# A change to a kernel

A Trainium2 kernel in raw Bass. Each change is traced through the code before it is run; then its result is given, and at the end why.

## The inputs

From the reference program:

~~~python
kernel_name = 'mk_xattn_ffn_d1_seqx_r8_70d7e3'
~~~

The reference program's inputs, by name, type and shape:

~~~text
x: float32 [128, 64, 128]
ctx_1024: float32 [128, 64, 128]
L0_xattn_W_diff: float32 [128, 128]
L0_xattn_b_diff: float32 [128]
L0_xattn_ln_g: float32 [128]
L0_xattn_ln_b: float32 [128]
L0_xattn_W1: float32 [512, 128]
L0_xattn_b1: float32 [512]
L0_xattn_W2: float32 [128, 512]
L0_xattn_b2: float32 [128]
L0_ffn_weight: float32 [128, 128]
L0_ffn_bias: float32 [128]
~~~

## The kernel

This version passes the check below. Parts that the changes do not touch are left out, as marked.

~~~python
from contextlib import ExitStack
import concourse.bass as bass
from concourse import mybir
F32 = mybir.dt.float32
F32R = mybir.dt.float32r
BF16 = mybir.dt.bfloat16
F16 = mybir.dt.float16
F8 = mybir.dt.float8e4
ALU = mybir.AluOpType
ACT = mybir.ActivationFunctionType
AX = mybir.AxisListType
P = 128
LN_EPS = 1e-5
PROB_EPS = 1e-8
TANH_GAIN, TANH_SHIFT = 0.499, 0.5
E4M3FN_MAX = 448.0
E4M3_SAFE = 128.0
class Piece:
    def __init__(self, n, at, g):
        self.n, self.at, self.g, self.buf, self.live = n, at, g, n % 2, True
NO_PIECE = Piece(-1, 0, 0)
NO_PIECE.live = False
def pieces_of(sizes):
    return [Piece(n, sum(sizes[:n]), g) for n, g in enumerate(sizes)]
def wait(eng, sem, count):
    if count <= 0:
        return
    eng.wait_ge(sem, count)
def is_piece(k, n):
    return k.live and k.n == n
def run_steps(pieces, last_lag, step):
    for n in range(len(pieces) + last_lag):
        step(lambda lag, n=n: pieces[n - lag] if 0 <= n - lag < len(pieces) else NO_PIECE)
def xattn_ffn_kernel(nc, x, ctx_in, W_diff, b_diff, ln_g, ln_b, W1, b1, W2, b2, Wf, bf, out):
    B, S, D = x.shape
    HID = W1.shape[0]
    HB = HID // P
    assert D == P and 2 * S == P
    T = B * S // P
    G = 4
    C = G * D
    NC = T // G
    chunks = pieces_of([G] * NC)
    pairs = pieces_of([G] * (NC - 1) + [2] * 2)
    pieces = pieces_of([G] * (NC - 1) + [2] * 2)
    NA, NP = len(pairs), len(pieces)
    EPW = 256
    x_d = x.rearrange("b s d -> (b s) d").rearrange("(t p) d -> p t d", p=P)
    ctx_d = ctx_in.rearrange("b s d -> (b s) d").rearrange("(t p) d -> p t d", p=P)
    out_d = out.rearrange("b s d -> (b s) d").rearrange("(t p) d -> p t d", p=P)
    EARLY = 10
    NORMS = NC - 2
    BF_HERE = NP - 2
    XQ_HERE = NP - 3
    with ExitStack() as ctx:
        def sb(name, shape, dt=F32):
            return ctx.enter_context(nc.sbuf_tensor(name, shape, dt))
        def sem(name):
            return ctx.enter_context(nc.semaphore(name))
        bank = [ctx.enter_context(nc.psum_tensor(f"bank{i}", [P, 512], F32)) for i in range(8)]
        X = sb("X", [P, T * D])
        TQK = sb("TQK", [P, 2 * T * D])
        TQ = TQK[:, 0:T * D]
        TK = TQK[:, T * D:2 * T * D]
        F = sb("F", [P, T * D])
        PV = sb("PV", [P, T * (D + 1)])
        SUM = sb("SUM", [P, 2 * T])
        SUMQ, SUMK = SUM[:, 0:T], SUM[:, T:2 * T]
        NORM = sb("NORM", [P, 2 * T])
        RNORM = sb("RNORM", [P, 2 * T])
        GAINQ = sb("GAINQ", [P, T])
        GAINK = sb("GAINK", [P, T])
        HALFK = sb("HALFK", [P, T])
        SHIFT = sb("SHIFT", [P, T])
        NRATIO = sb("NRATIO", [P, T])
        LRATIO = sb("LRATIO", [P, T])
        VARF = NRATIO
        RSTDF = HALFK
        ident = sb("ident", [P, P])
        half_c = sb("half_c", [P, 1])
        pow_c = sb("pow_c", [P, T - EARLY * G])
        eps_c = sb("eps_c", [P, T - EARLY * G])
        WdT = sb("WdT", [P, D])
        W1h = sb("W1h", [P, HID], F32R)
        W1l = sb("W1l", [P, HID], F32R)
        b1c = sb("b1c", [P, HB])
        b1_raw = sb("b1_raw", [P, HB])
        W2T = sb("W2T", [P, HB * D])
# ... lines 89 to 103 left out
        diff_c, dT_c = q_c, vT_c
# ... lines 105 to 116 left out
        orstd = sb("orstd", [P, 2 * G])
        hid_c = TQ[:, 0:2 * HB * C]
        h_c = (E_c[:, C:2 * C], q_c[:, C:2 * C])
        xq_c = ctx_c[:, 0:C // 2].bitcast(F8)
        xqT_c = ctx_c[:, C:2 * C].bitcast(BF16)
        xq16_c = LN_c[:, 3 * C:4 * C].bitcast(BF16)
        r16_c = LN_c[:, 2 * C:3 * C].bitcast(F16)
        Wd_raw = E_c[:, 0:D]
        W1_raw, W1u = LN_c[:, 2 * C:2 * C + HB * D], LN_c[:, 3 * C:3 * C + HID]
        W2_raw = lT_c[:, 0:HID]
        wq = [SUM[:, :], NORM[:, :], RNORM[:, :]]
        centre = E_c[:, D:2 * D]
        sel_raw = E_c[:, 2 * D:3 * D]
        VT_B, P_B = (bank[0], bank[7]), (bank[1], bank[2], bank[6])
        D_B, L_B, S_B, EP_B = bank[2], bank[3], (bank[4], bank[7]), (bank[5], bank[6], bank[1])
        M1_B, M2_B, HT_B, XQ_B, FF_B = (bank[2], bank[3], bank[7]), (bank[4], bank[1]), bank[0], bank[5], bank[6]
        def chunk(t, k):
            return t[:, k.at * D:(k.at + k.g) * D]
        def buf(t, k, width=C):
            return t[:, k.buf * width:k.buf * width + k.g * width // G]
        def tile(t, k, i):
            return t[:, k.buf * C + i * D:k.buf * C + (i + 1) * D]
        def hid(k, j):
            return hid_c[:, (k.buf * HB + j) * C:(k.buf * HB + j) * C + k.g * D]
        def m1_bank(k, j):
            return M1_B[(HB * k.n + j) % 3][:, 0:k.g * D]
        def ep_bank(k, i):
            return EP_B[(k.at + i) // 2 % 3]
        def tanh_both(k):
            return TQK[:, :].rearrange("p (s c) -> p s c", s=2)[:, :, k.at * D:(k.at + k.g) * D]
        def ln_both(k):
            return LN_c[:, :].rearrange("p (b s c) -> p b s c", b=2, s=2)[:, k.buf, :, 0:k.g * D]
        def ln_tile(side, k, i):
            at = (2 * k.buf + side) * C + i * D
            return LN_c[:, at:at + D]
        def tiles(ap):
            return ap.rearrange("p (t d) -> p t d", d=D)
        def of_tiles(t, k):
            return t[:, k.at:k.at + k.g]
        def per_tile(t, k, i):
            return t[:, k.at + i:k.at + i + 1]
        def all_tile(t, k, i, width=D):
            return t[:, (k.at + i) * width:(k.at + i + 1) * width]
        def over_tiles(row, g=G):
            return row.unsqueeze(1).broadcast_to([P, g, D])
        def over_features(col, g):
            return col.unsqueeze(2).broadcast_to([P, g, D])
        def pv_chunk(k):
            w = D + 1
            return PV[:, k.at * w:(k.at + k.g) * w].rearrange("p (t w) -> p t w", w=w)[:, :, 0:D]
# ... lines 167 to 181 left out
        x_bn, x_halves, x_terms = sem("x_bn"), sem("x_halves"), sem("x_terms")
        x_var, x_rstd, xb_ready = sem("x_var"), sem("x_rstd"), sem("xb_ready")
        q_ready, pb_ps, pq_ready = sem("q_ready"), sem("pb_ps"), sem("pq_ready")
        tanh_k, tanh_q = sem("tanh_k"), sem("tanh_q")
        vT_ps, vT_sb, P_ps, P_sb = sem("vT_ps"), sem("vT_sb"), sem("P_ps"), sem("P_sb")
        norm_step, halfk_ready, norms, lratio = sem("norm_step"), sem("halfk_ready"), sem("norms"), sem("lratio")
        kpart, ln_ready, diff_ready, lr_ready = sem("kpart"), sem("ln_ready"), sem("diff_ready"), sem("lr_ready")
        dT_ps, dT_sb, lT_ps, lT_sb = sem("dT_ps"), sem("dT_sb"), sem("lT_ps"), sem("lT_sb")
        s_ps, e_ready, ep_ps, rden, f_half = sem("s_ps"), sem("e_ready"), sem("ep_ps"), sem("rden"), sem("f_half")
        fvar_ready, feps_ready = sem("fvar_ready"), sem("feps_ready")
        h_ready, hT_ps, hi_ready, lo_ready = sem("h_ready"), sem("hT_ps"), sem("hi_ready"), sem("lo_ready")
        m1_ps, gelu_ready, m2_ps, o_ready = sem("m1_ps"), sem("gelu_ready"), sem("m2_ps"), sem("o_ready")
        fln_ready, frstd, ovar_ready, oeps_ready, orstd_ready = (
            sem("fln_ready"), sem("frstd"), sem("ovar_ready"), sem("oeps_ready"), sem("orstd_ready"))
        xn_ready, x1_ready, x1_bn, x1_halves, x1_terms, x1_var, x1_rstd = (
            sem("xn_ready"), sem("x1_ready"), sem("x1_bn"), sem("x1_halves"), sem("x1_terms"), sem("x1_var"),
# ... lines 198 to 202 left out
        CONSTS = 8
        W_AT = 6
        block = ctx.enter_context(nc.Block())
        @block.sync
        def _(sp):
            def load(k):
                wait(sp, tanh_k, k.n - 1)
                wait(sp, vT_ps, k.n - 1)
                sp.dma_start(tiles(buf(ctx_c, k)), ctx_d[:, k.at:k.at + k.g]).then_inc(ctx_sem[k.buf], 16)
                wait(sp, x_var, k.n - 1)
                sp.dma_start(tiles(chunk(X, k)), x_d[:, k.at:k.at + k.g]).then_inc(x_in[k.buf], 16)
            for k in chunks[0:5]:
                load(k)
            sp.dma_start(W1_raw.rearrange("p (j d) -> p j d", d=D),
                         W1.rearrange("(j p) d -> p j d", p=P)).then_inc(w_in, 16)
            load(chunks[5])
            sp.dma_start(W2_raw, W2).then_inc(w_in, 16)
            load(chunks[6])
            sp.dma_start(g_col[:, :], ln_g.unsqueeze(1), allow_slow_non_contiguous=True).then_inc(w_in, 16)
            sp.dma_start(b_col[:, :], ln_b.unsqueeze(1), allow_slow_non_contiguous=True).then_inc(w_in, 16)
            sp.dma_start(b1_raw[:, :], b1.rearrange("(j p) -> p j", p=P),
                         allow_slow_non_contiguous=True).then_inc(w_in, 16)
            for k in chunks[7:]:
                load(k)
            for row, vec in ((b2_r, b2), (g_r, ln_g), (bf_r, bf)):
                sp.dma_start(row, vec.unsqueeze(0).broadcast_to([P, D])).then_inc(rows_in, 16)
            sp.wait_ge(bd_hl_ready, 1)
            sp.dma_start(Wf_raw, Wf).then_inc(wf_in, 16)
            def phase3(at):
                k = at(4)
                if k.live and k.n < XQ_HERE:
                    sp.wait_ge(xq16_ready, k.n + 1)
                    wait(sp, ff_ps, k.n - 1)
                    sp.dma_start_transpose(tiles(buf(xqT_c, k)), buf(xq16_c, k)).then_inc(xqT_in[k.buf], 16)
                k = at(6)
                if k.live:
                    sp.wait_ge(y_ready, k.n + 1)
                    sp.dma_start(out_d[:, k.at:k.at + k.g], tiles(chunk(F, k))).then_inc(stored, 16)
            run_steps(pieces, 6, phase3)
            sp.wait_ge(stored, 16 * NP)
        @block.gpsimd
        def _(pool):
            pool.memset(ident[:, :], 0.0).then_inc(consts, 1)
            pool.wait_ge(consts, 1)
            pool.affine_select(out=ident[:, :], in_=ident[:, :], compare_op=ALU.not_equal, fill=1.0,
                               base=0, pattern=[[-1, P]], channel_multiplier=1).then_inc(consts, 1)
            pool.memset(pow_c[:, :], -0.5).then_inc(consts, 1)
            pool.wait_ge(consts, 3)
            pool.tensor_scalar(centre, ident[:, :], -1.0 / D, None, ALU.add).then_inc(consts, 1)
            pool.memset(eps_c[:, :], LN_EPS).then_inc(consts, 1)
            pool.tensor_copy(ident8[:, :], ident[:, :], saturate=False).then_inc(consts, 1)
            pool.memset(half_c[:, :], TANH_SHIFT).then_inc(consts, 1)
            pool.memset(PV[:, :].rearrange("p (t w) -> p t w", w=D + 1)[:, :, D:D + 1], -1.0).then_inc(consts, 1)
            def phase1(at):
                k = at(0)
                if k.live:
                    pool.wait_ge(x_var, k.n + 1)
                    wait(pool, q_ready, k.n - 1)
                    pool.tensor_tensor(buf(xrstd, k, G), buf(xvar, k, G), pow_c[:, 0:k.g], ALU.pow).then_inc(x_rstd, 1)
                k = at(1)
                if k.live:
                    pool.wait_ge(q_ready, k.n + 1)
                    if is_piece(k, 0):
                        pool.wait_ge(br_in, 16)
                    pool.tensor_tensor(tiles(chunk(X, k)), tiles(chunk(X, k)), over_tiles(b_r, k.g),
                                       ALU.add).then_inc(xb_ready, 1)
            run_steps(chunks, 1, phase1)
            def phase2(at):
                k = at(0)
                if k.live:
                    wait(pool, dT_ps, k.n - 1)
                    if is_piece(k, NORMS):
                        pool.wait_ge(norms, 2)
                    for i in range(k.g):
                        last = pool.tensor_scalar(tile(diff_c, k, i), all_tile(TK, k, i), per_tile(GAINK, k, i),
                                                  per_tile(SHIFT, k, i), ALU.mult, ALU.add)
                    last.then_inc(kpart, 1)
            pool.wait_ge(norms, 1)
            run_steps(pairs, 0, phase2)
            def add_b2(k):
                pool.wait_ge(h_ready, k.n + 1)
                pool.dma_start(tiles(chunk(F, k)), over_tiles(b2_r, k.g), accum_op=ALU.add).then_inc(b2_added[k.n % 3], 16)
            pool.wait_ge(rows_ready, 1)
            add_b2(pieces[0])
            n = [0]
            def link(ins):
                n[0] += 1
                ins.then_inc(wf_step, 1)
                pool.wait_ge(wf_step, n[0])
            pool.wait_ge(wf_in, 16)
            link(pool.tensor_scalar(wq[0], Wf_raw, E4M3FN_MAX, -E4M3FN_MAX, ALU.min, ALU.max))
            link(pool.tensor_scalar(wq[1], wq[0], E4M3_SAFE, -E4M3_SAFE, ALU.min, ALU.max))
            link(pool.tensor_copy(Wf8[:, :], wq[1], saturate=False))
            link(pool.tensor_copy(wq[1], Wf8[:, :]))
# ... lines 297 to 303 left out
            link(pool.tensor_tensor(wq[2], wq[2], wq[0], ALU.mult))
            pool.tensor_tensor(wq[1], wq[1], wq[2], ALU.add).then_inc(wf_q, 1)
            def phase3(at):
                k = at(0)
                if k.live and k.n > 0:
                    add_b2(k)
                k = at(2)
                if k.live:
                    pool.wait_ge(ovar_ready, k.n + 1)
                    wait(pool, xn_ready, k.n - 1)
                    pool.tensor_tensor(buf(ovar, k, G), buf(sso, k, G), eps_c[:, 0:k.g], ALU.add).then_inc(oeps_ready, 1)
                    pool.wait_ge(oeps_ready, k.n + 1)
                    pool.tensor_tensor(buf(orstd, k, G), buf(ovar, k, G), pow_c[:, 0:k.g],
                                       ALU.pow).then_inc(orstd_ready, 1)
                k = at(4)
                if k.live and k.n < BF_HERE:
                    pool.wait_ge(xq_ready, k.n + 1)
                    pool.dma_start(tiles(chunk(F, k)), over_tiles(bf_r, k.g), accum_op=ALU.add).then_inc(bf_added[k.n % 3], 16)
                if is_piece(k, 0):
                    late = slice(EARLY * G, T)
                    pool.wait_ge(fvar_ready, NA)
                    pool.tensor_tensor(VARF[:, late], VARF[:, late], eps_c[:, :], ALU.add).then_inc(feps_ready, 1)
                    pool.wait_ge(feps_ready, 1)
                    pool.tensor_tensor(RSTDF[:, late], VARF[:, late], pow_c[:, :], ALU.pow).then_inc(frstd, 1)
                k3 = at(3)
                if k3.live:
                    pool.wait_ge(x1_var, k3.n + 1)
                    wait(pool, xq_ready, k3.n - 1)
                    pool.tensor_tensor(buf(xrstd, k3, G), buf(xvar, k3, G), pow_c[:, 0:k3.g], ALU.pow).then_inc(x1_rstd, 1)
                if k.live and k.n >= BF_HERE:
                    pool.wait_ge(xq_ready, k.n + 1)
                    pool.tensor_tensor(tiles(chunk(F, k)), tiles(chunk(F, k)), over_tiles(bf_r, k.g),
                                       ALU.add).then_inc(bf_done, 1)
            run_steps(pieces, 4, phase3)
        @block.scalar
        def _(act):
            act.dma_start(Wd_raw, W_diff).then_inc(wd_in, 16)
            act.dma_start(bd_r, b_diff.unsqueeze(0).broadcast_to([P, D])).then_inc(bd_in, 16)
            act.dma_start(b_r, ln_b.unsqueeze(0).broadcast_to([P, D])).then_inc(br_in, 16)
            act.wait_ge(wd_ps, 1)
            act.activation(WdT[:, :], bank[6][:, 0:D], ACT.Copy).then_inc(wd_sb, 1)
            def phase1(at):
                k = at(0)
                if k.live:
                    act.wait_ge(ctx_sem[k.buf], 16 * (k.n // 2 + 1))
                    for i in range(k.g):
                        last = act.activation(all_tile(TK, k, i), tile(ctx_c, k, i), ACT.Tanh,
                                              accum_out=per_tile(SUMK, k, i))
                    last.then_inc(tanh_k, 1)
                    act.wait_ge(vT_ps, k.n + 1)
# ... lines 354 to 368 left out
                if is_piece(k, W_AT + 2):
                    act.wait_ge(w1u_sb, 1)
                    act.wait_ge(w_in, 16 * 5)
                    act.activation(W1h[:, :], W1u, ACT.Identity, scale=g_col[:, 0:1]).then_inc(w_sb, 1)
            run_steps(chunks, 2, phase1)
            act.preload_act_table_set("natural_log_exp_and_others")
            def upper_half(h):
                act.wait_ge(hT_ps, h.n + 1)
                wait(act, m1_ps, HB * (h.n - 1))
                act.activation(buf(hTh, h), HT_B[:, 0:h.g * D], ACT.Copy).then_inc(hi_ready, 1)
            def gelu(m, j):
                act.wait_ge(m1_ps, HB * m.n + (j + 1))
                if j == 0:
                    wait(act, m2_ps, m.n - 1)
                act.activation(hid(m, j), m1_bank(m, j), ACT.Gelu, bias=b1c[:, j:j + 1]).then_inc(gelu_ready, 1)
            def squares(k):
                act.wait_ge(f_half, (k.at + k.g) // 2)
                for i in range(k.g):
                    last = act.activation(all_tile(TK, k, i), all_tile(F, k, i), ACT.Square,
                                          scale=float(D) ** -0.5, accum_out=per_tile(VARF, k, i))
                last.then_inc(fvar_ready, 1)
            def phase2(at):
                k = at(0)
                if k.live:
                    wait(act, lr_ready, k.n - 1)
                    wait(act, lT_ps, k.n - 1)
                    act.activation(ln_both(k), tanh_both(k), ACT.Ln, bias=half_c[:, 0:1],
                                   scale=TANH_GAIN).then_inc(ln_ready, 1)
                if is_piece(k, 0):
                    act.wait_ge(norms, 2)
                    act.activation(LRATIO[:, :], NRATIO[:, :], ACT.Ln).then_inc(lratio, 1)
                k = at(2)
                if k.live:
                    act.wait_ge(s_ps, k.n + 1)
                    wait(act, ep_ps, k.n - 1)
                    act.activation(buf(E_c, k, G * S), S_B[k.buf][:, 0:k.g * S], ACT.Exp,
                                   scale=-float(D) ** -0.5).then_inc(e_ready, 1)
                if is_piece(k, NA - 3):
                    upper_half(pieces[0])
                if is_piece(k, NA - 1):
                    act.preload_act_table_set("gelu_and_others")
                    gelu(pieces[0], 0)
                    gelu(pieces[0], 1)
                    upper_half(pieces[1])
                    squares(pairs[NA - 3])
                    gelu(pieces[0], 2)
                    squares(pairs[NA - 2])
                    gelu(pieces[0], 3)
                    squares(pairs[NA - 1])
                k = at(1)
                if k.live:
                    wait(act, s_ps, k.n - 1)
                    act.wait_ge(dT_ps, k.n + 1)
                    act.activation(buf(dT_c, k), D_B[:, 0:k.g * D], ACT.Copy).then_inc(dT_sb, 1)
                    act.wait_ge(lT_ps, k.n + 1)
                    act.activation(buf(lT_c, k), L_B[:, 0:k.g * D], ACT.Copy).then_inc(lT_sb, 1)
                k = at(3)
                if k.live and k.n < NA - 3:
                    squares(k)
                if is_piece(k, EARLY - 1):
                    cols = slice(0, EARLY * G)
                    act.wait_ge(fvar_ready, EARLY)
                    act.activation(VARF[:, cols], VARF[:, cols], ACT.Ln, bias=eps_c[:, 0:1]).then_inc(fln_ready, 1)
                    act.wait_ge(fln_ready, 1)
                    act.activation(RSTDF[:, cols], VARF[:, cols], ACT.Exp, scale=-0.5).then_inc(frstd, 1)
            act.wait_ge(w_done, 1)
            act.wait_ge(b1_ready, 1)
            act.wait_ge(sel_ready, 1)
            run_steps(pairs, 2, phase2)
            def phase3(at):
                h, m, o, c, q = at(0), at(1), at(2), at(4), at(5)
                if m.live and m.n > 0:
                    gelu(m, 0)
                    gelu(m, 1)
                if is_piece(m, 1):
                    act.wait_ge(wf_ps, 1)
                    act.activation(WfT[:, :], XQ_B[:, 0:D], ACT.Copy).then_inc(wf_sb, 1)
                if h.live and h.n > 1:
                    upper_half(h)
                if o.live:
                    act.wait_ge(o_ready, o.n + 1)
                    wait(act, oeps_ready, o.n - 1)
                    for i in range(o.g):
                        last = act.activation(all_tile(TK, o, i), all_tile(F, o, i), ACT.Square,
                                              scale=float(D) ** -0.5,
                                              accum_out=sso[:, o.buf * G + i:o.buf * G + i + 1])
                    last.then_inc(ovar_ready, 1)
                if m.live and m.n > 0:
                    gelu(m, 2)
                    gelu(m, 3)
                if c.live and c.n < XQ_HERE:
                    act.wait_ge(xq_ready, c.n + 1)
                    if c.n > 1:
                        act.wait_ge(xqT_in[c.buf], 16 * (c.n // 2))
                    act.activation(buf(xq16_c, c), buf(xq_c, c), ACT.Copy).then_inc(xq16_ready, 1)
                if q.live and q.n >= XQ_HERE:
                    act.wait_ge(xqT_ps, q.n - XQ_HERE + 1)
                    wait(act, ff_ps, q.n - 1)
                    act.activation(buf(xqT_c, q), XQ_B[:, 0:q.g * D], ACT.Copy).then_inc(xqT_sb, 1)
                if q.live:
                    act.wait_ge(ff_ps, q.n + 1)
                    wait(act, y_ready, q.n - 1)
                    act.activation(buf(r16_c, q), FF_B[:, 0:q.g * D], ACT.Copy).then_inc(r16_ready, 1)
            run_steps(pieces, 5, phase3)
        @block.vector
        def _(dve):
            def centre_row(row, steps_before):
                n = steps_before
                dve.tensor_reduce(row_mean[:, :], row, AX.X, ALU.add).then_inc(row_step, 1)
                dve.wait_ge(row_step, n + 1)
                dve.tensor_scalar(row_mean[:, :], row_mean[:, :], 1.0 / D, None, ALU.mult).then_inc(row_step, 1)
                dve.wait_ge(row_step, n + 2)
                return dve.tensor_scalar(row, row, row_mean[:, :], None, ALU.subtract)
            def split_row(row, hl, steps_before):
                n = steps_before
                dve.tensor_copy(hl, row).then_inc(hl_step, 1)
                dve.wait_ge(hl_step, n + 1)
                low = hl[S:P, :]
                return dve.tensor_tensor(low, row[S:P, :], low.bitcast(F32), ALU.subtract)
# ... lines 488 to 497 left out
            def stats_terms(k, taken, halves):
                st = xstat[:, k.buf * G * 6:(k.buf * G + k.g) * 6].rearrange("p (t s) -> p t s", s=6)
                mv = xmv[:, k.buf * G * 2:(k.buf * G + k.g) * 2].rearrange("p (t s) -> p t s", s=2)
                gap = buf(xgap, k, G)
                dve.wait_ge(taken, k.n + 1)
                dve.tensor_tensor(mv, st[:, :, 1:3], st[:, :, 4:6], ALU.add)
                dve.tensor_tensor(gap, st[:, :, 1], st[:, :, 4], ALU.subtract).then_inc(halves, 1)
            def stats_halves(k, halves, terms):
                mv = xmv[:, k.buf * G * 2:(k.buf * G + k.g) * 2].rearrange("p (t s) -> p t s", s=2)
                gap = buf(xgap, k, G)
                dve.wait_ge(halves, k.n + 1)
                dve.scalar_tensor_tensor(out=gap, in0=gap, scalar=0.25, in1=gap, op0=ALU.mult, op1=ALU.mult)
                dve.tensor_scalar(mv[:, :, 1], mv[:, :, 1], 1.0 / D, LN_EPS, ALU.mult, ALU.add)
                dve.tensor_scalar(mv[:, :, 0], mv[:, :, 0], 0.5, None, ALU.mult).then_inc(terms, 1)
            def stats_var(k, terms, done):
                mv = xmv[:, k.buf * G * 2:(k.buf * G + k.g) * 2].rearrange("p (t s) -> p t s", s=2)
                dve.wait_ge(terms, k.n + 1)
                dve.tensor_tensor(buf(xvar, k, G), buf(xgap, k, G), mv[:, :, 1], ALU.add).then_inc(done, 1)
            def take_norms(first, end, part):
                cols, n = slice(first * G, end * G), 2 * part
# ... lines 518 to 520 left out
                dve.tensor_scalar(norm, sums, TANH_GAIN, TANH_SHIFT * D + PROB_EPS,
                                  ALU.mult, ALU.add).then_inc(norm_step, 1)
                dve.wait_ge(norm_step, n + 1)
                dve.reciprocal(rnorm, norm).then_inc(norm_step, 1)
                dve.wait_ge(norm_step, n + 2)
                dve.tensor_scalar(HALFK[:, cols], rnorm[:, 1], TANH_SHIFT, None, ALU.mult).then_inc(halfk_ready, 1)
                dve.tensor_scalar(GAINK[:, cols], rnorm[:, 1], -TANH_GAIN, None, ALU.mult)
                dve.tensor_scalar(GAINQ[:, cols], rnorm[:, 0], TANH_GAIN, None, ALU.mult)
                dve.tensor_tensor(NRATIO[:, cols], norm[:, 1], rnorm[:, 0], ALU.mult)
                dve.wait_ge(halfk_ready, part + 1)
                dve.scalar_tensor_tensor(out=SHIFT[:, cols], in0=rnorm[:, 0], scalar=TANH_SHIFT, in1=HALFK[:, cols],
                                         op0=ALU.mult, op1=ALU.subtract).then_inc(norms, 1)
                dve.wait_ge(norms, part + 1)
            def phase1(at):
                s, q, r = at(0), at(1), at(3)
# ... lines 536 to 540 left out
                if r.live:
                    dve.wait_ge(tanh_q, r.n + 1)
                    dve.wait_ge(pb_ps, r.n + 1)
                    dve.tensor_tensor(chunk(F, r), P_B[r.n % 3][:, 0:r.g * D], chunk(F, r), ALU.add).then_inc(pq_ready, 1)
                if is_piece(r, W_AT):
                    dve.wait_ge(w_ps, 1)
# ... lines 547 to 549 left out
                if is_piece(q, NC - 1):
                    dve.wait_ge(w_sb, 1)
                    dve.scalar_tensor_tensor(out=W1l[:, :], in0=bank[3][:, :], scalar=g_col[:, 0:1],
                                             in1=W1h[:, :].bitcast(F32), op0=ALU.mult,
                                             op1=ALU.subtract).then_inc(w_done, 1)
                if s.live:
                    wait(dve, q_ready, s.n - 1)
# ... lines 557 to 566 left out
                if is_piece(r, NORMS - 1):
                    take_norms(0, NORMS, 0)
                    dve.wait_ge(b1_ps, 1)
                    dve.tensor_tensor(b1c[:, :], bank[5][:, 0:HB], b1_raw[:, :], ALU.add).then_inc(b1_ready, 1)
            run_steps(chunks, 3, phase1)
            take_norms(NORMS, NC, 1)
            def take_h(h):
                wait(dve, hT_ps, h.n - 1)
                dve.tensor_tensor(tiles(h_c[h.buf][:, 0:h.g * D]), tiles(chunk(F, h)), over_features(of_tiles(RSTDF, h), h.g),
                                  ALU.mult).then_inc(h_ready, 1)
            def lower_half(h):
                dve.wait_ge(hi_ready, h.n + 1)
                dve.tensor_tensor(buf(hTl, h), HT_B[:, 0:h.g * D], buf(hTh, h).bitcast(F32),
                                  ALU.subtract).then_inc(lo_ready, 1)
            def phase2(at):
                k = at(0)
                if k.live:
                    dve.wait_ge(kpart, k.n + 1)
                    for i in range(k.g):
                        last = dve.scalar_tensor_tensor(out=tile(diff_c, k, i), in0=all_tile(TQ, k, i),
                                                        scalar=per_tile(GAINQ, k, i),
                                                        in1=tile(diff_c, k, i), op0=ALU.mult, op1=ALU.add)
                    last.then_inc(diff_ready, 1)
                    dve.wait_ge(ln_ready, k.n + 1)
                    if is_piece(k, 0):
                        dve.wait_ge(lratio, 1)
                    for i in range(k.g):
                        last = dve.scalar_tensor_tensor(out=ln_tile(1, k, i), in0=ln_tile(0, k, i),
                                                        scalar=per_tile(LRATIO, k, i), in1=ln_tile(1, k, i),
                                                        op0=ALU.add, op1=ALU.subtract)
                    last.then_inc(lr_ready, 1)
                k = at(2)
                if k.live:
                    dve.wait_ge(ep_ps, k.n + 1)
                    for i in range(0, k.g, 2):
                        o = k.buf * G + i
                        last = dve.reciprocal(nrden[:, o:o + 2],
                                              ep_bank(k, i)[:, :].rearrange("p (t w) -> p t w", w=EPW)[:, :, D])
                    last.then_inc(rden, 1)
                    dve.wait_ge(rden, k.n + 1)
                    for i in range(k.g):
                        ep = ep_bank(k, i)[:, (i % 2) * EPW:(i % 2) * EPW + D]
                        last = dve.scalar_tensor_tensor(out=all_tile(F, k, i), in0=ep,
                                                        scalar=nrden[:, k.buf * G + i:k.buf * G + i + 1],
                                                        in1=all_tile(F, k, i), op0=ALU.mult, op1=ALU.add)
                        if i % 2 == 1:
                            last.then_inc(f_half, 1)
                if is_piece(k, NA - 5):
                    dve.wait_ge(frstd, 1)
                    take_h(pieces[0])
                if is_piece(k, NA - 3):
                    lower_half(pieces[0])
                    dve.wait_ge(dT_ps, NA - 1)
                    take_h(pieces[1])
                if is_piece(k, NA - 1):
                    lower_half(pieces[1])
            dve.wait_ge(rows_in, 16 * 3)
            centre_row(b2_r, 2).then_inc(rows_ready, 1)
            dve.wait_ge(pq_ready, NC)
            run_steps(pairs, 2, phase2)
            def output(o):
                dve.wait_ge(m2_ps, o.n + 1)
                dve.wait_ge(b2_added[o.n % 3], 16 * (o.n // 3 + 1))
                dve.tensor_tensor(chunk(F, o), M2_B[o.buf][:, 0:o.g * D], chunk(F, o), ALU.add).then_inc(o_ready, 1)
            def residual(x1):
                dve.wait_ge(orstd_ready, x1.n + 1)
                for i in range(x1.g):
                    last = dve.scalar_tensor_tensor(out=all_tile(F, x1, i), in0=all_tile(F, x1, i),
                                                    scalar=orstd[:, x1.buf * G + i:x1.buf * G + i + 1],
                                                    in1=g_r, op0=ALU.mult, op1=ALU.mult)
                last.then_inc(xn_ready, 1)
                dve.wait_ge(xn_ready, x1.n + 1)
                dve.tensor_tensor(chunk(F, x1), chunk(X, x1), chunk(F, x1), ALU.add).then_inc(x1_ready, 1)
            def x1_moments(x1):
                dve.wait_ge(x1_ready, x1.n + 1)
                for i in range(x1.g):
                    at_i = x1.buf * G + i
                    last = dve.bn_stats(xstat[:, at_i * 6:at_i * 6 + 6], all_tile(F, x1, i))
                last.then_inc(x1_bn, 1)
            def quantise(q):
                wait(dve, xq16_ready, min(q.n - 1, XQ_HERE))
                wait(dve, xqT_ps, q.n - 1 - XQ_HERE)
                dve.wait_ge(x1_rstd, q.n + 1)
                for i in range(q.g):
                    m = (q.buf * G + i) * 2
                    last = dve.tensor_scalar(tile(xq_c, q, i), all_tile(F, q, i), xmv[:, m:m + 1],
                                             xrstd[:, q.buf * G + i:q.buf * G + i + 1],
                                             ALU.subtract, ALU.mult, saturate=False)
                last.then_inc(xq_ready, 1)
            def result(y):
                dve.wait_ge(r16_ready, y.n + 1)
                if y.n < BF_HERE:
                    dve.wait_ge(bf_added[y.n % 3], 16 * (y.n // 3 + 1))
                else:
                    dve.wait_ge(bf_done, y.n - BF_HERE + 1)
                dve.tensor_tensor(chunk(F, y), buf(r16_c, y), chunk(F, y), ALU.add).then_inc(y_ready, 1)
            def phase3(at):
                h, o, x1, q, y = at(0), at(2), at(3), at(4), at(6)
                if h.live:
                    if is_piece(h, EARLY):
                        dve.wait_ge(frstd, 2)
                    if h.n > 1:
                        take_h(h)
                    if o.live:
                        output(o)
                    if x1.live:
                        residual(x1)
                        x1_moments(x1)
                    if q.live:
                        quantise(q)
                    if x1.live:
                        wait(dve, x1_rstd, x1.n - 1)
                        stats_terms(x1, x1_bn, x1_halves)
                    if h.n > 1:
                        lower_half(h)
                    if x1.live:
                        stats_halves(x1, x1_halves, x1_terms)
                        stats_var(x1, x1_terms, x1_var)
                else:
                    if o.live:
                        output(o)
                    if x1.live:
                        residual(x1)
                        x1_moments(x1)
                        wait(dve, x1_rstd, x1.n - 1)
                        stats_terms(x1, x1_bn, x1_halves)
                        stats_halves(x1, x1_halves, x1_terms)
                        stats_var(x1, x1_terms, x1_var)
                    if q.live:
                        quantise(q)
                if y.live:
                    result(y)
            dve.wait_ge(xb_ready, NC)
            run_steps(pieces, 6, phase3)
        @block.tensor
        def _(pe):
# ... lines 703 to 742 left out
            last.then_inc(b1_ps, 1)
            def turn_h(h):
                pe.wait_ge(h_ready, h.n + 1)
                wait(pe, lo_ready, h.n)
                wait(pe, hi_ready, h.n)
                for i in range(h.g):
                    last = pe.transpose(HT_B[:, i * D:(i + 1) * D], h_c[h.buf][:, i * D:(i + 1) * D], ident[:, :])
                last.then_inc(hT_ps, 1)
            def mlp1(m, j):
                if j == 0:
                    pe.wait_ge(hi_ready, m.n + 1)
                    pe.wait_ge(lo_ready, m.n + 1)
                wait(pe, gelu_ready, HB * m.n + (j - 2))
                ps = m1_bank(m, j)
                w_hi, w_lo = W1h[:, j * P:(j + 1) * P], W1l[:, j * P:(j + 1) * P]
                pe.matmul(ps, w_hi, buf(hTh, m), start=True, stop=False)
                pe.matmul(ps, w_hi, buf(hTl, m), start=False, stop=False)
                pe.matmul(ps, w_lo, buf(hTh, m), start=False, stop=True).then_inc(m1_ps, 1)
            def mlp2(m, j):
                if j == 0:
                    wait(pe, o_ready, m.n - 1)
                pe.wait_ge(gelu_ready, HB * m.n + (j + 1))
                for i in range(m.g):
                    last = pe.matmul(M2_B[m.buf][:, i * D:(i + 1) * D], hid(m, j)[:, i * D:(i + 1) * D],
                                     W2T[:, j * D:(j + 1) * D], start=(j == 0 and i == 0), stop=(j == HB - 1),
                                     skip_group_check=True)
                if j == HB - 1:
                    last.then_inc(m2_ps, 1)
            def phase2(at):
                k = at(2)
                if k.live:
                    pe.wait_ge(e_ready, k.n + 1)
                    for i in range(k.g):
                        o = (i % 2) * EPW
                        if i % 2 == 0:
                            wait(pe, f_half, (k.at + i) // 2 - 2)
                        for b in range(2):
                            rows_b = slice(b * S, (b + 1) * S)
                            last = pe.matmul(ep_bank(k, i)[rows_b, o:o + D + 1],
                                             buf(E_c, k, G * S)[rows_b, i * S:(i + 1) * S],
                                             all_tile(PV, k, i, D + 1)[rows_b, :], start=True, stop=True)
                    last.then_inc(ep_ps, 1)
                if is_piece(k, NA - 3):
                    turn_h(pieces[0])
                if is_piece(k, NA - 1):
                    mlp1(pieces[0], 2)
                    turn_h(pieces[1])
                k = at(1)
                if k.live:
                    pe.wait_ge(dT_sb, k.n + 1)
                    pe.wait_ge(lT_sb, k.n + 1)
                    wait(pe, e_ready, k.n - 1)
                    for i in range(k.g):
                        for b in range(2):
                            rows_b = slice(b * S, (b + 1) * S)
                            last = pe.matmul(S_B[k.buf][rows_b, i * S:(i + 1) * S], tile(lT_c, k, i)[:, rows_b],
                                             tile(dT_c, k, i)[:, rows_b], start=True, stop=True)
                    last.then_inc(s_ps, 1)
                if is_piece(k, NA - 1):
                    mlp1(pieces[0], 0)
                    mlp1(pieces[0], 1)
                k = at(0)
                if k.live:
                    pe.wait_ge(diff_ready, k.n + 1)
                    wait(pe, dT_sb, k.n)
                    for i in range(k.g):
                        last = pe.transpose(D_B[:, i * D:(i + 1) * D], tile(diff_c, k, i), ident[:, :])
                    last.then_inc(dT_ps, 1)
                    pe.wait_ge(lr_ready, k.n + 1)
                    wait(pe, lT_sb, k.n)
                    for i in range(k.g):
                        last = pe.transpose(L_B[:, i * D:(i + 1) * D], ln_tile(1, k, i), ident[:, :])
                    last.then_inc(lT_ps, 1)
            pe.wait_ge(pq_ready, NC)
            pe.wait_ge(w_done, 1)
            run_steps(pairs, 2, phase2)
            def phase3(at):
                h, m, q = at(0), at(1), at(5)
                if m.live and m.n > 0:
                    mlp1(m, 0)
                    mlp1(m, 1)
                if h.live and h.n > 1:
                    turn_h(h)
                if is_piece(m, 1):
                    pe.wait_ge(f_half, T // 2)
                    pe.wait_ge(wf_q, 1)
                    pe.transpose(XQ_B[:, 0:D], wq[1], ident[:, :]).then_inc(wf_ps, 1)
                if is_piece(q, 0):
                    pe.wait_ge(wf_sb, 1)
                if q.live and q.n >= XQ_HERE:
                    pe.wait_ge(xq_ready, q.n + 1)
                    wait(pe, xqT_sb, q.n - XQ_HERE)
                    for i in range(q.g):
                        last = pe.matmul(XQ_B[:, i * D:(i + 1) * D], tile(xq_c, q, i), ident8[:, :],
                                         start=True, stop=True)
                    last.then_inc(xqT_ps, 1)
                if m.live:
                    mlp2(m, 0)
                    if m.n > 0:
                        mlp1(m, 2)
                    mlp2(m, 1)
                    mlp1(m, 3)
                    mlp2(m, 2)
                    mlp2(m, 3)
                if q.live and q.n < XQ_HERE:
                    pe.wait_ge(xqT_in[q.buf], 16 * (q.n // 2 + 1))
                if q.live and q.n >= XQ_HERE:
                    pe.wait_ge(xqT_sb, q.n - XQ_HERE + 1)
                if q.live:
                    wait(pe, r16_ready, q.n)
                    for i in range(q.g):
                        last = pe.matmul(FF_B[:, i * D:(i + 1) * D], tile(xqT_c, q, i), WfT[:, :],
                                         start=True, stop=True)
                    last.then_inc(ff_ps, 1)
            run_steps(pieces, 5, phase3)
_INS = ['x', 'ctx_1024', 'L0_xattn_W_diff', 'L0_xattn_b_diff', 'L0_xattn_ln_g', 'L0_xattn_ln_b', 'L0_xattn_W1',
        'L0_xattn_b1', 'L0_xattn_W2', 'L0_xattn_b2', 'L0_ffn_weight', 'L0_ffn_bias']
def kernel(**inputs):
# ... lines 861 to 866 left out
    for name in _INS:
        a = _np.ascontiguousarray(inputs[name])
        arrays[f"in_{name}_dram"] = a
        args.append(nc.dram_tensor(f"in_{name}_dram", a.shape, _mybir.dt.from_np(a.dtype), kind="ExternalInput").ap())
    shape = arrays["in_x_dram"].shape
    args.append(nc.dram_tensor("out_0_dram", shape, _mybir.dt.float32, kind="ExternalOutput").ap())
# ... lines 873 to 876 left out
~~~

## The check

Each version is built for the chip and then run in the instruction-level simulator with its race detector on. The run must end, and the outputs must be finite and agree with the reference within bounds. A version can fail by a data race, a semaphore race, a deadlock, NaN or inf, wrong values, a read of memory that it has not written, or a refusal by the build. The simulator fills memory that was never written with NaN and refuses most reads of bytes that still belong to an earlier tile.

## Change 1, to the kernel above

~~~diff
--- before.py
+++ after.py
@@ -48,7 +48,7 @@
     x_d = x.rearrange("b s d -> (b s) d").rearrange("(t p) d -> p t d", p=P)
     ctx_d = ctx_in.rearrange("b s d -> (b s) d").rearrange("(t p) d -> p t d", p=P)
     out_d = out.rearrange("b s d -> (b s) d").rearrange("(t p) d -> p t d", p=P)
-    EARLY = 10
+    EARLY = 4
     NORMS = NC - 2
     BF_HERE = NP - 2
     XQ_HERE = NP - 3
@@ -78,8 +78,8 @@
         RSTDF = HALFK
         ident = sb("ident", [P, P])
         half_c = sb("half_c", [P, 1])
-        pow_c = sb("pow_c", [P, T - EARLY * G])
-        eps_c = sb("eps_c", [P, T - EARLY * G])
+        pow_c = sb("pow_c", [P, 2 * G])
+        eps_c = sb("eps_c", [P, 2 * G])
         WdT = sb("WdT", [P, D])
         W1h = sb("W1h", [P, HID], F32R)
         W1l = sb("W1l", [P, HID], F32R)
@@ -121,6 +121,7 @@
         xqT_c = ctx_c[:, C:2 * C].bitcast(BF16)
         xq16_c = LN_c[:, 3 * C:4 * C].bitcast(BF16)
         r16_c = LN_c[:, 2 * C:3 * C].bitcast(F16)
+        qpart_c = RNORM[:, :]
         Wd_raw = E_c[:, 0:D]
         W1_raw, W1u = LN_c[:, 2 * C:2 * C + HB * D], LN_c[:, 3 * C:3 * C + HID]
         W2_raw = lT_c[:, 0:HID]
@@ -134,6 +135,12 @@
             return t[:, k.at * D:(k.at + k.g) * D]
         def buf(t, k, width=C):
             return t[:, k.buf * width:k.buf * width + k.g * width // G]
+        def by_act(k):
+            return k.g // 2
+        def by_dve(k):
+            return 3 if k.g == G else k.g
+        def wholes(n):
+            return min(n, NC - 1)
         def tile(t, k, i):
             return t[:, k.buf * C + i * D:k.buf * C + (i + 1) * D]
         def hid(k, j):
@@ -185,7 +192,9 @@
         tanh_k, tanh_q = sem("tanh_k"), sem("tanh_q")
         vT_ps, vT_sb, P_ps, P_sb = sem("vT_ps"), sem("vT_sb"), sem("P_ps"), sem("P_sb")
         norm_step, halfk_ready, norms, lratio = sem("norm_step"), sem("halfk_ready"), sem("norms"), sem("lratio")
-        kpart, ln_ready, diff_ready, lr_ready = sem("kpart"), sem("ln_ready"), sem("diff_ready"), sem("lr_ready")
+        kpart, kpart_act, ln_ready, diff_ready, lr_ready = (
+            sem("kpart"), sem("kpart_act"), sem("ln_ready"), sem("diff_ready"), sem("lr_ready"))
+        qpart, diff_pool, lnq_pool, lr_pool = sem("qpart"), sem("diff_pool"), sem("lnq_pool"), sem("lr_pool")
         dT_ps, dT_sb, lT_ps, lT_sb = sem("dT_ps"), sem("dT_sb"), sem("lT_ps"), sem("lT_sb")
         s_ps, e_ready, ep_ps, rden, f_half = sem("s_ps"), sem("e_ready"), sem("ep_ps"), sem("rden"), sem("f_half")
         fvar_ready, feps_ready = sem("fvar_ready"), sem("feps_ready")
@@ -273,10 +282,28 @@
                     wait(pool, dT_ps, k.n - 1)
                     if is_piece(k, NORMS):
                         pool.wait_ge(norms, 2)
-                    for i in range(k.g):
+                    for i in range(by_act(k), k.g):
                         last = pool.tensor_scalar(tile(diff_c, k, i), all_tile(TK, k, i), per_tile(GAINK, k, i),
                                                   per_tile(SHIFT, k, i), ALU.mult, ALU.add)
                     last.then_inc(kpart, 1)
+                    if k.g == G:
+                        i = G - 1
+                        pool.wait_ge(kpart, k.n + 1)
+                        if is_piece(k, 0):
+                            pool.wait_ge(norms, 2)
+                        pool.tensor_scalar(qpart_c, all_tile(TQ, k, i), per_tile(GAINQ, k, i), None,
+                                           ALU.mult).then_inc(qpart, 1)
+                        pool.wait_ge(qpart, k.n + 1)
+                        pool.tensor_tensor(tile(diff_c, k, i), qpart_c, tile(diff_c, k, i),
+                                           ALU.add).then_inc(diff_pool, 1)
+                        pool.wait_ge(ln_ready, k.n + 1)
+                        if is_piece(k, 0):
+                            pool.wait_ge(lratio, 1)
+                        pool.tensor_scalar(ln_tile(0, k, i), ln_tile(0, k, i), per_tile(LRATIO, k, i), None,
+                                           ALU.add).then_inc(lnq_pool, 1)
+                        pool.wait_ge(lnq_pool, k.n + 1)
+                        pool.tensor_tensor(ln_tile(1, k, i), ln_tile(0, k, i), ln_tile(1, k, i),
+                                           ALU.subtract).then_inc(lr_pool, 1)
             pool.wait_ge(norms, 1)
             run_steps(pairs, 0, phase2)
             def add_b2(k):
@@ -319,12 +346,6 @@
                 if k.live and k.n < BF_HERE:
                     pool.wait_ge(xq_ready, k.n + 1)
                     pool.dma_start(tiles(chunk(F, k)), over_tiles(bf_r, k.g), accum_op=ALU.add).then_inc(bf_added[k.n % 3], 16)
-                if is_piece(k, 0):
-                    late = slice(EARLY * G, T)
-                    pool.wait_ge(fvar_ready, NA)
-                    pool.tensor_tensor(VARF[:, late], VARF[:, late], eps_c[:, :], ALU.add).then_inc(feps_ready, 1)
-                    pool.wait_ge(feps_ready, 1)
-                    pool.tensor_tensor(RSTDF[:, late], VARF[:, late], pow_c[:, :], ALU.pow).then_inc(frstd, 1)
                 k3 = at(3)
                 if k3.live:
                     pool.wait_ge(x1_var, k3.n + 1)
@@ -334,6 +355,15 @@
                     pool.wait_ge(xq_ready, k.n + 1)
                     pool.tensor_tensor(tiles(chunk(F, k)), tiles(chunk(F, k)), over_tiles(bf_r, k.g),
                                        ALU.add).then_inc(bf_done, 1)
+                v = at(-4)
+                if v.live and (v.n % 2 == 1 or v.n == NP - 1):
+                    pool.wait_ge(fvar_ready, v.n + 1)
+                    two = slice(pieces[v.n // 2 * 2].at, v.at + v.g)
+                    n = v.n // 2 - EARLY // 2 + 1
+                    cols = two.stop - two.start
+                    pool.tensor_tensor(VARF[:, two], VARF[:, two], eps_c[:, 0:cols], ALU.add).then_inc(feps_ready, 1)
+                    pool.wait_ge(feps_ready, n)
+                    pool.tensor_tensor(RSTDF[:, two], VARF[:, two], pow_c[:, 0:cols], ALU.pow).then_inc(frstd, 1)
             run_steps(pieces, 4, phase3)
         @block.scalar
         def _(act):
@@ -387,10 +417,19 @@
                     last = act.activation(all_tile(TK, k, i), all_tile(F, k, i), ACT.Square,
                                           scale=float(D) ** -0.5, accum_out=per_tile(VARF, k, i))
                 last.then_inc(fvar_ready, 1)
+            def kparts(k):
+                wait(act, dT_ps, k.n - 1)
+                if is_piece(k, NORMS):
+                    act.wait_ge(norms, 2)
+                for i in range(by_act(k)):
+                    last = act.activation(tile(diff_c, k, i), all_tile(TK, k, i), ACT.Identity,
+                                          bias=per_tile(SHIFT, k, i), scale=per_tile(GAINK, k, i))
+                last.then_inc(kpart_act, 1)
             def phase2(at):
                 k = at(0)
                 if k.live:
                     wait(act, lr_ready, k.n - 1)
+                    wait(act, lr_pool, wholes(k.n - 1))
                     wait(act, lT_ps, k.n - 1)
                     act.activation(ln_both(k), tanh_both(k), ACT.Ln, bias=half_c[:, 0:1],
                                    scale=TANH_GAIN).then_inc(ln_ready, 1)
@@ -403,18 +442,13 @@
                     wait(act, ep_ps, k.n - 1)
                     act.activation(buf(E_c, k, G * S), S_B[k.buf][:, 0:k.g * S], ACT.Exp,
                                    scale=-float(D) ** -0.5).then_inc(e_ready, 1)
-                if is_piece(k, NA - 3):
-                    upper_half(pieces[0])
                 if is_piece(k, NA - 1):
                     act.preload_act_table_set("gelu_and_others")
                     gelu(pieces[0], 0)
                     gelu(pieces[0], 1)
                     upper_half(pieces[1])
-                    squares(pairs[NA - 3])
                     gelu(pieces[0], 2)
-                    squares(pairs[NA - 2])
                     gelu(pieces[0], 3)
-                    squares(pairs[NA - 1])
                 k = at(1)
                 if k.live:
                     wait(act, s_ps, k.n - 1)
@@ -422,8 +456,14 @@
                     act.activation(buf(dT_c, k), D_B[:, 0:k.g * D], ACT.Copy).then_inc(dT_sb, 1)
                     act.wait_ge(lT_ps, k.n + 1)
                     act.activation(buf(lT_c, k), L_B[:, 0:k.g * D], ACT.Copy).then_inc(lT_sb, 1)
+                k = at(-1)
+                if k.live:
+                    kparts(k)
+                k = at(2)
+                if is_piece(k, NA - 3):
+                    upper_half(pieces[0])
                 k = at(3)
-                if k.live and k.n < NA - 3:
+                if k.live and k.n < EARLY:
                     squares(k)
                 if is_piece(k, EARLY - 1):
                     cols = slice(0, EARLY * G)
@@ -434,6 +474,8 @@
             act.wait_ge(w_done, 1)
             act.wait_ge(b1_ready, 1)
             act.wait_ge(sel_ready, 1)
+            act.wait_ge(norms, 1)
+            kparts(pairs[0])
             run_steps(pairs, 2, phase2)
             def phase3(at):
                 h, m, o, c, q = at(0), at(1), at(2), at(4), at(5)
@@ -456,6 +498,9 @@
                 if m.live and m.n > 0:
                     gelu(m, 2)
                     gelu(m, 3)
+                v = at(-4)
+                if v.live:
+                    squares(v)
                 if c.live and c.n < XQ_HERE:
                     act.wait_ge(xq_ready, c.n + 1)
                     if c.n > 1:
@@ -581,8 +626,9 @@
             def phase2(at):
                 k = at(0)
                 if k.live:
+                    dve.wait_ge(kpart_act, k.n + 1)
                     dve.wait_ge(kpart, k.n + 1)
-                    for i in range(k.g):
+                    for i in range(by_dve(k)):
                         last = dve.scalar_tensor_tensor(out=tile(diff_c, k, i), in0=all_tile(TQ, k, i),
                                                         scalar=per_tile(GAINQ, k, i),
                                                         in1=tile(diff_c, k, i), op0=ALU.mult, op1=ALU.add)
@@ -590,7 +636,7 @@
                     dve.wait_ge(ln_ready, k.n + 1)
                     if is_piece(k, 0):
                         dve.wait_ge(lratio, 1)
-                    for i in range(k.g):
+                    for i in range(by_dve(k)):
                         last = dve.scalar_tensor_tensor(out=ln_tile(1, k, i), in0=ln_tile(0, k, i),
                                                         scalar=per_tile(LRATIO, k, i), in1=ln_tile(1, k, i),
                                                         op0=ALU.add, op1=ALU.subtract)
@@ -663,8 +709,8 @@
             def phase3(at):
                 h, o, x1, q, y = at(0), at(2), at(3), at(4), at(6)
                 if h.live:
-                    if is_piece(h, EARLY):
-                        dve.wait_ge(frstd, 2)
+                    if h.n >= EARLY:
+                        dve.wait_ge(frstd, 2 + (h.n - EARLY) // 2)
                     if h.n > 1:
                         take_h(h)
                     if o.live:
@@ -770,6 +816,8 @@
                     last.then_inc(m2_ps, 1)
             def phase2(at):
                 k = at(2)
+                if is_piece(k, NA - 3):
+                    turn_h(pieces[0])
                 if k.live:
                     pe.wait_ge(e_ready, k.n + 1)
                     for i in range(k.g):
@@ -782,8 +830,6 @@
                                              buf(E_c, k, G * S)[rows_b, i * S:(i + 1) * S],
                                              all_tile(PV, k, i, D + 1)[rows_b, :], start=True, stop=True)
                     last.then_inc(ep_ps, 1)
-                if is_piece(k, NA - 3):
-                    turn_h(pieces[0])
                 if is_piece(k, NA - 1):
                     mlp1(pieces[0], 2)
                     turn_h(pieces[1])
@@ -804,11 +850,13 @@
                 k = at(0)
                 if k.live:
                     pe.wait_ge(diff_ready, k.n + 1)
+                    pe.wait_ge(diff_pool, wholes(k.n + 1))
                     wait(pe, dT_sb, k.n)
                     for i in range(k.g):
                         last = pe.transpose(D_B[:, i * D:(i + 1) * D], tile(diff_c, k, i), ident[:, :])
                     last.then_inc(dT_ps, 1)
                     pe.wait_ge(lr_ready, k.n + 1)
+                    pe.wait_ge(lr_pool, wholes(k.n + 1))
                     wait(pe, lT_sb, k.n)
                     for i in range(k.g):
                         last = pe.transpose(L_B[:, i * D:(i + 1) * D], ln_tile(1, k, i), ident[:, :])
~~~

### Trace

1. Hunks in order.
- `EARLY` 10 to 4; `pow_c`, `eps_c` become `[P, 2*G]`, 8 columns.
- New name `qpart_c = RNORM[:, :]`; helpers `by_act`, `by_dve`, `wholes`.
- Semaphores `kpart_act`, `qpart`, `diff_pool`, `lnq_pool`, `lr_pool`.
- Pool phase2: kpart only from tile `by_act(k)`; whole pieces get tile 3 of diff and of LN.
- Pool phase3: single late block removed, `v = at(-4)` block added (VARF, RSTDF, `feps_ready`, `frstd`).
- ACT: `kparts`; wait on `lr_pool`; `upper_half(pieces[0])` moved later; late squares moved to phase3 `at(-4)`.
- DVE: wait on `kpart_act`, loops over `by_dve(k)`, new `frstd` counts.
- PE: `turn_h(pieces[0])` earlier (bank 0), waits on `diff_pool`, `lr_pool`.

2. Sizes. `wq` holds a 128-column matrix in `SUM [P, 2*T]`, so T = 64, NC = 16, NA = NP = 17. Pieces 0..14 have g = 4; pieces 15 and 16 have g = 2, at 60 and 62. HB = 4, NORMS = 14. The two constant tiles shrink, so space does not grow.

3. Do 8 columns suffice? Besides the memsets, printed uses are `pow_c[:, 0:k.g]` and `eps_c[:, 0:k.g]` (up to 4), `eps_c[:, 0:1]` and the v block. There v=5 gives `slice(16, 24)`, cols 8; v=15 gives `slice(56, 62)`, cols 6; v=16 gives `slice(62, 64)`, cols 2. All fit.

4. Tile split. For g=4 ACT writes tiles 0,1 and Pool tiles 2,3; DVE finishes 0,1,2 and Pool finishes 3. For g=2 ACT writes 0, Pool 1, DVE finishes both and Pool's extra part is skipped. Every tile has one first writer and one finisher. DVE waits `kpart_act` and `kpart` at k.n+1. ACT Identity computes TK*GAINK + SHIFT, the same value as Pool's mult/add. The Trainium skill's ScalarE page permits [128,1] pointers for scale and bias.

5. Is `diff_c` (alias `q_c`) free when `kparts(pairs[0])` writes it? ACT has finished its own phase1, and `act.wait_ge(norms, 1)` is met at DVE's step 16, whose q is chunk 15. Before the change Pool wrote these same bytes after `norms` 1. Part of phase1 is left out, so the readers of q_c there cannot all be seen, but ACT's wait is no weaker than that and its tanh work precedes it in queue order. Kparts of piece 1 runs in step 0 after `act.wait_ge(norms, 2)`. Piece n+1 in step n waits `dT_ps >= n`, meaning piece n-1, the last user of that buffer, was transposed. Piece 16 runs in step 15 with `dT_ps >= 15`, covering piece 14.

6. Does `qpart_c` destroy RNORM while DVE needs it? `take_norms` reads `rnorm` for HALFK, GAINK, GAINQ, NRATIO and SHIFT, and the last increments `norms`. Pool's first write follows `pool.wait_ge(norms, 2)`, past both calls, and DVE is a strict FIFO. Within Pool, `qpart` k.n+1 is waited before the read; the next piece's write comes after the wait on `lnq_pool`, an instruction later than that read. `wq[2]` reuse on Pool follows the same waits. Shape is [P,128] against a tile of 128.

7. Pool's tile 3. The diff add waits on `kpart` and `qpart`. LN side 0 gets +LRATIO after `ln_ready` and, at piece 0, `lratio`; then `lnq_pool` is waited and side 1 = side 0 - side 1, which is DVE's (in0+s)-in1. All operands are in SBUF, and each core works its own partitions, so the skill's warning on cross-core reads does not bite.

8. Counts for 15 pool increments. PE asks `wholes(k.n+1)`: piece 0 asks 1, piece 7 asks 8, piece 14 asks 15, pieces 15 and 16 ask 15. ACT before Ln asks `wholes(k.n-1)`: piece 2 asks 1, piece 15 asks 14 (piece 13), piece 16 asks 15 (piece 14). Exactly the buffer's last user each time.

9. Phase2 cycle? Pool piece k needs `ln_ready` k+1, ACT step k. ACT step k needs `dT_ps` k, from PE step k-1, which needs `diff_pool` and `lr_pool` k, from Pool piece k-1, which needs ACT step k-1. DVE step k needs `kpart_act` k+1, from ACT step k-1, placed ahead of that step's `squares(k-4)`. Pool's wait for `norms` 2 depends only on phase1. Indices strictly descend, so no cycle.

10. Late squares. ACT phase3 step n runs `squares(n+4)`: pieces 4..16 at steps 0..12, each once; phase2 covers 0..3. `fvar_ready` is 4 at the EARLY wait, and v.n+1 after each. LRATIO read NRATIO on ACT in step 0, and `squares(0)` in step 3 overwrites it only after waiting for `f_half`, which DVE increments after its own wait for `lratio`. The squares overwrite TK only after `f_half`, which lies behind every kpart and LN chain of that piece.

11. `feps_ready` and `frstd`. v = 5,7,9,11,13,15,16 give n = 1,2,3,4,5,6,7. `frstd` reaches 1 from ACT plus 7 from Pool, 8 in total. DVE asks 2 for h=4 and 5, 3 for h=6, 7 for h=15 (2+11//2), 8 for h=16. For h=15 the needed block is v=15, the sixth Pool increment, making 7: right. The two incrementers are ordered, since Pool's first needs `fvar_ready` 6, issued by ACT after its own `frstd`. `add_b2` changes F only after `h_ready`, which follows the squares that read it.

12. Phase3 cycle? DVE step h needs Pool step at most h-3. Pool step s waits `h_ready` s+1, `ovar_ready` for s-2, `xq_ready` for s-4 and `fvar_ready` from ACT step s. ACT step s before its squares needs `hT_ps` s+1, `o_ready` s-1 and `m1_ps` for piece s-1; PE's mlp2 for it waits `o_ready` of s-2 pieces. DVE steps up to s satisfy these, and they use Pool steps up to s-1. At s=12 Pool serves h=16. No loop closes.

13. Moved transposes. PE `turn_h(pieces[0])` in step 16 needs `h_ready` 1, from DVE step 14, which needs `frstd` 1 from ACT step 6. ACT's `upper_half` in step 16 follows copies of piece 15, available from PE step 15. DVE's `lower_half` then closes; bank 0 has no printed phase2 user besides HT_B. `gelu(pieces[0], 3)` waits for PE phase3 step 1, which needs earlier gelus only. Removing the squares there drops an `f_half` wait, but bank 1 (M2_B[1], also EP_B) stays behind PE's `pe.wait_ge(f_half, T // 2)` and bank 4 behind the gelu that follows the last Exp.

14. Activation sets: Identity, Square and Copy are cheap functions that the Trainium skill's ScalarE page describes as filler in the sets; Ln and Exp still finish before the gelu preload.

15. Weighing: no fault emerges. The riskiest new access is Pool's write of `qpart_c` over RNORM, closed by `pool.wait_ge(norms, 2)`; next is the paired `frstd` count, which matches through h=16. What remains is the unseen lines of phase1 and take_norms. The forecast is a pass.

Verdict before the run: it passes the check (chance of passing: 90 in 100).

### Result

The version passed the check. It also gave the right result on a Trainium2 chip.

## Why change 1 passed

A near version failed with a data race:

~~~text
RaceCondition: Single-core race (core 0)
WRITE(TQK) without proper synchronization with prior op READ(TQK) which is Activation instruction #168, but this WRITE is only synchronized with Activation instructions through #156.
Prior Instruction I-985 : ACT Activation out=[dt.float32@LN_c_set:[[2048, 128], [1, 1024]]] in=[dt.float32@TQK_set:[[16384, 128], [8192, 2], [1, 512]], dt.float32@half_c_set:[[1, 128], [1, 1]], 0.499, 0] func=ActivationFunctionType.Ln  update:S[ln_ready]++1
[cut]
~~~

From that version to this one:

~~~diff
--- before.py
+++ after.py
@@ -122,4 +122,5 @@
         xq16_c = LN_c[:, 3 * C:4 * C].bitcast(BF16)
         r16_c = LN_c[:, 2 * C:3 * C].bitcast(F16)
+        qpart_c = RNORM[:, :]
         Wd_raw = E_c[:, 0:D]
         W1_raw, W1u = LN_c[:, 2 * C:2 * C + HB * D], LN_c[:, 3 * C:3 * C + HID]
@@ -289,8 +290,10 @@
                         i = G - 1
                         pool.wait_ge(kpart, k.n + 1)
-                        pool.tensor_scalar(all_tile(TK, k, i), all_tile(TQ, k, i), per_tile(GAINQ, k, i), None,
+                        if is_piece(k, 0):
+                            pool.wait_ge(norms, 2)
+                        pool.tensor_scalar(qpart_c, all_tile(TQ, k, i), per_tile(GAINQ, k, i), None,
                                            ALU.mult).then_inc(qpart, 1)
                         pool.wait_ge(qpart, k.n + 1)
-                        pool.tensor_tensor(tile(diff_c, k, i), all_tile(TK, k, i), tile(diff_c, k, i),
+                        pool.tensor_tensor(tile(diff_c, k, i), qpart_c, tile(diff_c, k, i),
                                            ALU.add).then_inc(diff_pool, 1)
                         pool.wait_ge(ln_ready, k.n + 1)
~~~

In a whole piece, Pool multiplies tile 3 of `TQ` by `GAINQ` before it reaches `pool.wait_ge(ln_ready, k.n + 1)`. ACT's `Ln` of the same piece reads `tanh_both(k)`, which covers both halves of `TQK`, so at that point `TK` is not yet free. The product therefore needs other memory, and `qpart_c = RNORM[:, :]` gives it that: 128 columns, exactly one tile.

The near version wrote the product to `all_tile(TK, k, i)`. Its message names a WRITE to `TQK` not ordered with the READ by I-985, an `Ln` over both halves (Activation #168, when the WRITE was synchronized only through #156). The writer is cut off; it is likely that Pool `tensor_scalar`, the write that the differing lines move away.

The new place has its own danger: `take_norms` on DVE reads `rnorm`. Both calls end in the `SHIFT` instruction that increments `norms`, and the earlier reads precede it on DVE's strict FIFO (skill page). `if is_piece(k, 0): pool.wait_ge(norms, 2)` holds Pool's first write behind both calls. Removing only that wait was not run. Later pieces reuse `qpart_c` only after Pool has waited on `lnq_pool`, incremented behind the read.

The deciding rule, that an overwrite must be ordered after the other engine's read, comes from the message; the addresses and waits come from the code.

The trace in hindsight. The forecast was right. Step 6 decided it, with step 7 for the order inside Pool; step 6 never compares `RNORM` with `TK`, which `Ln` still reads.

Step 12, "DVE step h needs Pool step at most h-3", is false: `residual` takes piece h-3, whose `orstd_ready` comes from Pool's `at(2)` in step h-1. The same step's later "up to s-1" is the right bound, and the order still closes.

Step 14 lists Square among functions the page calls filler; the page names relu, copy, identity and abs.

Step 5 rested partly on left-out phase1 lines, step 6 on the partly printed `take_norms`. The simulator pass settles those doubts for its race check; the chip run shows a right result there.

To carry over. When part of a piece's work moves to another engine and needs scratch space, check every reader of the scratch bytes, including a wide access such as `tanh_both(k)`, and that the writer waits for the last of them before its first write.
